# A change to a kernel

A Trainium2 kernel in Tile. Each change is traced through the code before it is run; then its result is given, and at the end why.

## The inputs

From the reference program:

~~~python
kernel_name = 'mk_conv_preact_d4_conv_nchw128_4a3cc7'
~~~

The reference program's inputs, by name, type and shape:

~~~text
x: float32 [8, 128, 64, 64]
L0_conv_conv_w: float32 [64, 64, 3, 3]
L0_conv_conv_b: float32 [64]
L0_conv_expand_w: float32 [64, 128]
L0_conv_concat_w: float32 [128, 64]
L0_conv_concat_b: float32 [64]
L0_conv_ln_g: float32 [64]
L0_conv_ln_b: float32 [64]
L0_conv_in_w: float32 [64, 256]
L0_conv_in_b: float32 [256]
L0_conv_conv1d_w: float32 [3, 128]
L0_conv_conv1d_b: float32 [128]
L0_conv_xproj_w: float32 [128, 36]
L0_conv_dt_w: float32 [4, 128]
L0_conv_dt_b: float32 [128]
L0_conv_A_log: float32 [128, 16]
L0_conv_D_ssm: float32 [128]
L0_conv_out_w: float32 [128, 64]
L0_conv_out_b: float32 [64]
L1_conv_w_down: float32 [128, 128, 9]
L1_conv_w_up: float32 [128, 128, 9]
L1_conv_w_right: float32 [128, 128, 9]
L1_conv_w_left: float32 [128, 128, 9]
L2_conv_w1: float32 [128, 128, 5, 1]
L2_conv_w3: float32 [128, 1, 3, 1]
L2_conv_w4: float32 [128, 3, 1, 8]
L3_conv_offset_w: float32 [27, 128, 3, 3]
L3_conv_offset_b: float32 [27]
L3_conv_dcn_w: float32 [128, 128, 3, 3]
L3_conv_dcn_b: float32 [128]
L3_conv_gamma: float32 [128]
L3_conv_beta: float32 [128]
~~~

## The kernel

This version passes the check below. Parts that the changes do not touch are left out, as marked.

~~~python
from contextlib import ExitStack
import numpy as np
import concourse.bass as bass
import concourse.tile as tile
from concourse import mybir
from concourse._compat import with_exitstack
from concourse.masks import make_identity
F32 = mybir.dt.float32
I32 = mybir.dt.int32
AF = mybir.ActivationFunctionType
ALU = mybir.AluOpType
PSUM = bass.MemoryType.PSUM
DRAM = bass.MemoryType.DRAM
P = 128
B, C, H, W = 8, 128, 64, 64
HW = H * W
NB2 = B // 2
GC, D, DI, N, R, KC = 64, 64, 128, 16, 4, 3
T = 512
TR = T // W
NCH = HW // T
KK = 9
SIDE = H + 3
NT = HW // P
@with_exitstack
def conv_preact_kernel(ctx: ExitStack, tc: tile.TileContext, a: dict, out: bass.AP):
    nc = tc.nc
# ... lines 28 to 34 stand in the diff
    make_identity(nc, ident)
    gmat = const.tile([P, P], F32, name="gmat")
    nc.gpsimd.memset(gmat, 0.25)
    gview = gmat.rearrange("p (g q) -> p g q", q=4)
    nc.gpsimd.affine_select(
        out=gview, in_=gview, pattern=[[-4, 32], [0, 4]], compare_op=ALU.is_ge,
        fill=0.0, base=0, channel_multiplier=1,
    )
    nc.gpsimd.affine_select(
        out=gview, in_=gview, pattern=[[4, 32], [0, 4]], compare_op=ALU.is_ge,
        fill=0.0, base=3, channel_multiplier=-1,
# ... lines 46 to 54 stand in the diff
    def group_stats(src, psum, tag):
        st = small.tile([P, 8, 6], F32, name="gn_st")
        for i in range(8):
            nc.vector.bn_stats(st[:, i, :], src[:, i * 512 : (i + 1) * 512])
        mv = small.tile([P, 2], F32, name="gn_mv")
        nc.vector.bn_aggr(mv, st.rearrange("p a s -> p (a s)"))
        ps = psum.tile([P, 512], F32, tag=tag, name="gn_ps")
        nc.tensor.matmul(ps[:, 0:1], lhsT=gmat, rhs=mv[:, 0:1], start=True, stop=True)
        gm = small.tile([P, 1], F32, name="gn_mean")
        nc.vector.tensor_copy(gm, ps[:, 0:1])
        dm = small.tile([P, 1], F32, name="gn_dm")
        nc.vector.tensor_sub(dm, mv[:, 0:1], gm)
        vv = small.tile([P, 1], F32, name="gn_vv")
        nc.vector.scalar_tensor_tensor(vv, dm, dm, mv[:, 1:2], ALU.mult, ALU.add)
        nc.tensor.matmul(ps[:, 1:2], lhsT=gmat, rhs=vv, start=True, stop=True)
        sd = small.tile([P, 1], F32, name="gn_sd")
        nc.scalar.activation(sd, ps[:, 1:2], AF.Sqrt, bias=eps)
        rs = small.tile([P, 1], F32, name="gn_rs")
        nc.vector.reciprocal(rs, sd)
# ... lines 74 to 249 stand in the diff
    with ExitStack() as ctx:
        wp = ctx.enter_context(tc.tile_pool(name="l1w", bufs=1))
        pp = ctx.enter_context(tc.tile_pool(name="l1ps", bufs=2, space=PSUM))
        for name in ("w_down", "w_up", "w_right", "w_left"):
            w = wp.tile([P, K, P], F32, name=name)
            nc.sync.dma_start(w, a[name])
            if name in ("w_down", "w_up"):
                views = [v.rearrange("p b (h w) -> p b h w", w=W) for v in X]
            else:
                views = [v.rearrange("p b (h w) -> p b w h", w=W) for v in X]
            reverse = name in ("w_up", "w_left")
            for s in range(1, H):
                cur = H - 1 - s if reverse else s
                prev = cur + 1 if reverse else cur - 1
                for i, v in enumerate(views):
                    ps = pp.tile([P, NB2, W], F32, tag=f"ps{i}", name=f"ps{i}")
                    for k in [PAD] + [k for k in range(K) if k != PAD]:
                        c0, c1 = max(0, PAD - k), min(W, W + PAD - k)
                        nc.tensor.matmul(
                            ps[:, :, c0:c1],
                            lhsT=w[:, k, :],
                            rhs=v[:, :, prev, c0 + k - PAD : c1 + k - PAD],
                            start=(k == PAD),
                            stop=(k == K - 1),
                        )
                    nc.vector.scalar_tensor_tensor(
                        v[:, :, cur, :], ps, 0.0, v[:, :, cur, :], ALU.max, ALU.add
                    )
def layer2_and_samples(tc, a, ident, slot, x1d, x3d, tables, group_stats, rows):
    nc = tc.nc
    with ExitStack() as ctx:
        wp = ctx.enter_context(tc.tile_pool(name="l2w", bufs=1))
        w2 = ctx.enter_context(tc.tile_pool(name="l2", bufs=2))
        pp = ctx.enter_context(tc.tile_pool(name="l2ps", bufs=4, space=PSUM))
        po = ctx.enter_context(tc.tile_pool(name="l2om", bufs=1, space=PSUM))
        w1 = wp.tile([P, 5, P], F32, name="w1")
        nc.sync.dma_start(w1, a["w1"])
        w3 = wp.tile([P, 3], F32, name="w3")
        nc.sync.dma_start(w3, a["w3"])
        w4s = wp.tile([P, 3, 8], F32, name="w4s")
        nc.sync.dma_start(w4s, a["w4"])
        w4 = wp.tile([P, 3, P], F32, name="w4")
        for k in range(3):
            nc.vector.tensor_copy(
                w4[:, k, :].rearrange("p (i g) -> p i g", g=8),
                w4s[:, k, :].unsqueeze(1).to_broadcast([P, 16, 8]),
            )
        offw = wp.tile([P, KK, 3 * KK], F32, name="offw")
        nc.sync.dma_start(offw, a["offset_w"])
        offb = wp.tile([3 * KK, 1], F32, name="offb")
        nc.sync.dma_start(offb, a["offset_b"])
        base_i = wp.tile([P, NT, 3, 3, 2], I32, name="base_i")
        for half in range(2):
            sl = slice(half * 64, half * 64 + 64)
            nc.gpsimd.iota(
                base_i[sl, :, :, :, 0], pattern=[[2, NT], [1, 3], [0, 3]],
                base=half - 1, channel_multiplier=0,
            )
            nc.gpsimd.iota(
                base_i[sl, :, :, :, 1], pattern=[[0, NT], [0, 3], [1, 3]],
                base=-1, channel_multiplier=1,
            )
        base = wp.tile([P, NT, 2 * KK], F32, name="base")
        nc.vector.tensor_copy(base, base_i.rearrange("p t i j c -> p t (i j c)"))
        zero = wp.tile([SIDE, 2, C], F32, name="zero")
        nc.gpsimd.memset(zero, 0.0)
        for b in range(B):
            tab = tables[b].rearrange("(y x) (q c) -> x y q c", x=SIDE, c=C)
            for q in range(4):
                gone = []
                for d in (q // 2, q % 2):
                    gone.append([(0, 2 - d), (2 - d + H, SIDE)])
                for y0, y1 in gone[0]:
                    nc.sync.dma_start(tab[:, y0:y1, q, :], zero[:, 0 : y1 - y0, :])
                yv = slice(2 - q // 2, 2 - q // 2 + H)
                for x0, x1 in gone[1]:
                    nc.sync.dma_start(
                        tab[x0:x1, yv, q, :].rearrange("x y c -> y x c"),
                        zero[0:H, 0 : x1 - x0, :],
                    )
        t1 = wp.tile([P, H + 2, W], F32, name="t1")
        nc.gpsimd.memset(t1, 0.0)
        for b in range(B):
            xb = slot(b)
            x3b = rows(xb)
            for q in range(NCH):
                s = slice(q * T, q * T + T)
                x1 = w2.tile([P, T], F32, name="x1")
                nc.sync.dma_start(x1, x1d[b][:, s])
                nc.gpsimd.tensor_add(xb[:, s], xb[:, s], x1)
            gm, rs = group_stats(xb, pp, "ps")
            xf = w2.tile([P, HW], F32, tag="xn", name="xn2", bufs=1)
            nc.vector.tensor_scalar(xf, xb, gm, rs, ALU.subtract, ALU.mult)
            xn = rows(xf)
            for g in range(NCH):
                r0 = g * TR
                ps = pp.tile([P, TR, W], F32, tag="ps", name="ps_t1")
                for k in (2, 0, 1, 3, 4):
                    o0, o1 = max(0, 2 - k - r0), min(TR, H + 2 - k - r0)
# ... lines 349 to 357 left out
            for g in range(NCH):
                r0 = g * TR
# ... lines 360 to 366 left out
                ps = pp.tile([P, TR, W], F32, tag="ps", name="ps_t4")
                for k in (1, 0, 2):
                    dx = 2 * (k - 1)
                    c0, c1 = max(0, -dx), min(W, W - dx)
# ... lines 371 to 378 left out
                xg = x3b[:, r0 : r0 + TR, :]
                nc.gpsimd.tensor_add(xg, xg, t3)
            nc.sync.dma_start(x3d[b], xb)
            gm, rs = group_stats(xb, pp, "ps")
            xf = w2.tile([P, HW], F32, tag="xn", name="xn3", bufs=1)
            nc.vector.tensor_scalar(xf, xb, gm, rs, ALU.subtract, ALU.mult)
            xn = rows(xf)
            tab = tables[b].rearrange("(y x) (q c) -> x y q c", x=SIDE, c=C)
            for t0 in range(0, NT, 4):
                ps = pp.tile([P, 4, P], F32, tag="ps", name="ps_tok")
# ... lines 389 to 393 left out
                for q in range(4):
                    dy, dx = q // 2, q % 2
# ... lines 396 to 403 left out
            for g in range(NCH):
                r0 = g * TR
                ps = pp.tile([P, TR, W], F32, tag="ps", name="ps_off")[0 : 3 * KK]
                for k in [4] + [k for k in range(KK) if k != 4]:
                    dy, dx = k // 3 - 1, k % 3 - 1
                    o0, o1 = max(0, -(r0 + dy)), min(TR, H - r0 - dy)
                    c0, c1 = max(0, -dx), min(W, W - dx)
# ... lines 411 to 450 left out
            mask = w2.tile([P, NT, KK], F32, name="mask", bufs=1)
# ... lines 452 to 462 left out
def layer3(tc, a, ident, eps, slot, x3d, tables, y_out):
    nc = tc.nc
    PAIR = 2
    G3, WT = 3, 8
    with ExitStack() as ctx:
        wp = ctx.enter_context(tc.tile_pool(name="l3w", bufs=1))
# ... lines 469 to 474 left out
        st = wp.tile([P, B * NCH, 6], F32, name="bn_st")
        with tc.tile_pool(name="l3m", bufs=1) as mp, tc.tile_pool(name="l3", bufs=2) as w2, tc.tile_pool(
            name="l3ps", bufs=2, space=PSUM
        ) as pp, tc.tile_pool(name="l3pr", bufs=1, space=PSUM) as pr_pool:
# ... lines 479 to 488 left out
            def sample(b, t, k0, wps, samp, col):
                idx, _ = views[b]
                got = w2.tile([P, G3, 4, C], F32, name="got", bufs=7)
                for k in range(G3):
                    nc.gpsimd.indirect_dma_start(
# ... lines 494 to 496 left out
                        in_offset=bass.IndirectOffsetOnAxis(ap=idx[:, t, k0 + k : k0 + k + 1], axis=0),
                    )
                prod = pr_pool.tile([P, 2, T], F32, name="prod")
                prod = prod[:, :, 0 : G3 * C].rearrange("p q (k c) -> p k q c", c=C)
                def weights(q0):
                    w = wps[:, t % WT, k0 : k0 + G3, q0 : q0 + 2]
                    return w.unsqueeze(3).to_broadcast([P, G3, 2, C])
# ... lines 504 to 507 left out
                ps = pp.tile([P, G3, P], F32, name="ps_s")
                for k in range(G3):
                    for q in range(2):
                        nc.tensor.matmul(
                            ps[:, k, :], lhsT=got[:, k, q, :], rhs=ident, start=(q == 0), stop=(q == 1)
                        )
                nc.scalar.copy(samp[:, k0 : k0 + G3, col : col + P], ps)
            def convolve(b, t0, samp):
                ps = pp.tile([P, PAIR * P], F32, name="ps_o")
                for k in range(KK):
                    nc.tensor.matmul(
                        ps, lhsT=dcn_w[:, k, :], rhs=samp[:, k, :], start=(k == 0), stop=(k == KK - 1)
                    )
                nc.scalar.activation(
                    slot(b)[:, t0 * P : (t0 + PAIR) * P], ps, AF.Identity, bias=dcn_b
                )
            with tc.manual_schedule():
# ... lines 525 to 527 left out
                for b in range(B):
                    _, wgt = views[b]
                    for t0 in range(0, NT, PAIR):
                        if t0 == NT // 2 and b + 1 < B:
                            begin(b + 1)
                        if t0 % WT == 0:
                            wps = pp.tile([P, WT, KK, 4], F32, name="wps")
                            nc.scalar.copy(wps, wgt[:, t0 : t0 + WT, :, :])
                        samp = w2.tile([P, KK, PAIR * P], F32, name="samp")
                        for j in range(PAIR):
                            for k0 in range(0, KK, G3):
                                sample(b, t0 + j, k0, wps, samp, j * P)
                                for work in later.pop(step, ()):
                                    work()
                                step += 1
                        later.setdefault(step + 1, []).append(
                            lambda b=b, t0=t0, samp=samp: convolve(b, t0, samp)
                        )
                        if (t0 + PAIR) * P % T == 0:
                            g = (t0 + PAIR) * P // T - 1
                            later.setdefault(step + 4, []).append(
                                lambda b=b, g=g: nc.vector.bn_stats(
                                    st[:, b * NCH + g, :], slot(b)[:, g * T : (g + 1) * T]
# ... lines 551 to 555 left out
        mv = wp.tile([P, 2], F32, name="bn_mv")
        nc.vector.bn_aggr(mv, st.rearrange("p a s -> p (a s)"))
        sc = wp.tile([P, 1], F32, name="bn_sc")
        nc.scalar.activation(sc, mv[:, 1:2], AF.Sqrt, bias=eps)
        nc.vector.reciprocal(sc, sc)
        nc.vector.tensor_mul(sc, sc, gamma)
        with tc.tile_pool(name="l3e", bufs=4) as ep:
            E = 2 * T
            for b in range(B):
                for g in range(HW // E):
                    s = slice(g * E, (g + 1) * E)
                    x3 = ep.tile([P, E], F32, name="x3")
                    nc.sync.dma_start(x3, x3d[b][:, s])
                    v = slot(b)[:, s]
                    nc.vector.tensor_scalar(v, v, mv[:, 0:1], sc, ALU.subtract, ALU.mult)
                    nc.scalar.activation(v, v, AF.Identity, bias=beta)
                    nc.vector.scalar_tensor_tensor(v, v, 0.1, v, ALU.mult, ALU.max)
                    nc.gpsimd.tensor_add(x3, x3, v)
                    nc.scalar.dma_start(y_out[b][:, s], x3)
def layouts(i):
    col = lambda v: v.reshape(-1, 1)
    return {
# ... lines 578 to 593 stand in the diff
        "D_ssm": col(i["L0_conv_D_ssm"]),
        "out_w": i["L0_conv_out_w"],
        "out_b": col(i["L0_conv_out_b"]),
        "w_down": i["L1_conv_w_down"].transpose(1, 2, 0),
        "w_up": i["L1_conv_w_up"].transpose(1, 2, 0),
        "w_right": i["L1_conv_w_right"].transpose(1, 2, 0),
        "w_left": i["L1_conv_w_left"].transpose(1, 2, 0),
        "w1": i["L2_conv_w1"].reshape(C, C, 5).transpose(1, 2, 0),
        "w3": i["L2_conv_w3"].reshape(C, 3),
        "w4": i["L2_conv_w4"].reshape(C, 3, 8),
        "offset_w": i["L3_conv_offset_w"].reshape(3 * KK, C, KK).transpose(1, 2, 0),
        "offset_b": col(i["L3_conv_offset_b"]),
        "dcn_w": i["L3_conv_dcn_w"].reshape(C, C, KK).transpose(1, 2, 0),
        "dcn_b": col(i["L3_conv_dcn_b"]),
        "gamma": col(i["L3_conv_gamma"]),
        "beta": col(i["L3_conv_beta"]),
    }
def kernel(**inputs):
    import concourse.bacc as _bacc
    from concourse.bass_utils import run_bass_kernel_spmd as _run
    nc = _bacc.Bacc("TRN2", target_bir_lowering=False, num_devices=1)
    arrays, args = {}, {}
    for name, v in layouts({k: np.asarray(v) for k, v in inputs.items()}).items():
        v = np.ascontiguousarray(v)
        arrays[f"in_{name}"] = v
        args[name] = nc.dram_tensor(f"in_{name}", v.shape, mybir.dt.from_np(v.dtype), kind="ExternalInput").ap()
    out = nc.dram_tensor("out", (B, C, H, W), F32, kind="ExternalOutput").ap()
# ... lines 621 to 623 left out
~~~

## The check

Each version is built for the chip and then run in the instruction-level simulator with its race detector on. The run must end, and the outputs must be finite and agree with the reference within bounds. A version can fail by a data race, a semaphore race, a deadlock, NaN or inf, wrong values, a read of memory that it has not written, or a refusal by the build. The simulator fills memory that was never written with NaN and refuses most reads of bytes that still belong to an earlier tile. Tile gives a tile its slot at its first write; tiles of one tag take their slots in the order in which the code first writes them, while other ready work may be reordered; a deadlock over slots is found when the kernel is built.

## Change 1, to the kernel above

~~~diff
--- before.py
+++ after.py
@@ -28,7 +28,6 @@
     x_in = a["x"].rearrange("b c h w -> b c (h w)")
     y_out = out.rearrange("b c h w -> b c (h w)")
     const = ctx.enter_context(tc.tile_pool(name="const", bufs=1))
-    big = ctx.enter_context(tc.tile_pool(name="big", bufs=1))
     small = ctx.enter_context(tc.tile_pool(name="small", bufs=2))
     dram = ctx.enter_context(tc.tile_pool(name="dram", bufs=1, space=DRAM))
     ident = const.tile([P, P], F32, name="ident")
@@ -46,9 +45,6 @@
     )
     eps = const.tile([P, 1], F32, name="eps")
     nc.gpsimd.memset(eps, 1e-5)
-    X = [big.tile([P, NB2, HW], F32, name=f"X{i}") for i in range(2)]
-    def slot(b):
-        return X[b // NB2][:, b % NB2, :]
     x1d = [dram.tile([C, HW], F32, name=f"x1d{b}") for b in range(B)]
     x3d = [dram.tile([C, HW], F32, name=f"x3d{b}") for b in range(B)]
     tables = [dram.tile([SIDE * SIDE, 4 * C], F32, name=f"table{b}") for b in range(B)]
@@ -74,176 +70,438 @@
         return gm, rs
     def rows(ap):
         return ap.rearrange("p (r w) -> p r w", w=W)
+    norm1 = const.tile([P, B, 2], F32, name="norm1")
+    layer0(tc, a, ident, gmat, x_in, x1d, norm1)
+    big = ctx.enter_context(tc.tile_pool(name="big", bufs=1))
+    X = [big.tile([P, NB2, HW], F32, name=f"X{i}") for i in range(2)]
+    def slot(b):
+        return X[b // NB2][:, b % NB2, :]
     for b in range(B):
-        nc.sync.dma_start(slot(b), x_in[b])
-    layer0(tc, a, slot, x1d, group_stats, rows)
+        nc.sync.dma_start(slot(b), x1d[b])
+        nc.vector.tensor_scalar(
+            slot(b), slot(b), norm1[:, b, 0:1], norm1[:, b, 1:2], ALU.subtract, ALU.mult
+        )
     layer1(tc, a, X)
     layer2_and_samples(tc, a, ident, slot, x1d, x3d, tables, group_stats, rows)
     layer3(tc, a, ident, eps, slot, x3d, tables, y_out)
-def layer0(tc, a, slot, x1d, group_stats, rows):
+def layer0(tc, a, ident, gmat, x_in, x1d, norm1):
     nc = tc.nc
+    CH = 2 * T
+    CR = CH // W
+    NCK = HW // CH
     with ExitStack() as ctx:
         wp = ctx.enter_context(tc.tile_pool(name="l0w", bufs=1))
         w2 = ctx.enter_context(tc.tile_pool(name="l0", bufs=2))
-        pb = ctx.enter_context(tc.tile_pool(name="l0bc", bufs=4, space=PSUM))
-        pm = ctx.enter_context(tc.tile_pool(name="l0ps", bufs=4, space=PSUM))
-        def load(name, shape, src):
+        pbc = ctx.enter_context(tc.tile_pool(name="l0bc", bufs=2, space=PSUM))
+        py = ctx.enter_context(tc.tile_pool(name="l0y", bufs=1, space=PSUM))
+        pcv = ctx.enter_context(tc.tile_pool(name="l0cv", bufs=2, space=PSUM))
+        pg = ctx.enter_context(tc.tile_pool(name="l0g", bufs=1, space=PSUM))
+        def load(name, shape, *parts):
             t = wp.tile(shape, F32, name=name)
-            nc.sync.dma_start(t, src)
+            for sl, src in parts:
+                nc.sync.dma_start(t[sl], src)
             return t
-        expand_w = load("expand_w", [D, 2 * D], a["expand_w"])
-        concat_w = load("concat_w", [2 * D, D], a["concat_w"])
-        in_w = load("in_w", [D, 2 * DI], a["in_w"])
-        xproj_w = load("xproj_w", [DI, R + 2 * N], a["xproj_w"])
-        dt_w = load("dt_w", [R, DI], a["dt_w"])
-        concat_b = load("concat_b", [D, 1], a["concat_b"])
-        ln_g = load("ln_g", [D, 1], a["ln_g"])
-        ln_b = load("ln_b", [D, 1], a["ln_b"])
-        in_b = load("in_b", [DI, 2], a["in_b"])
-        c1_w = load("c1_w", [DI, KC], a["conv1d_w"])
-        c1_b = load("c1_b", [DI, 1], a["conv1d_b"])
-        dt_b = load("dt_b", [DI, 1], a["dt_b"])
-        d_ssm = load("d_ssm", [DI, 1], a["D_ssm"])
-        a_neg = load("a_neg", [DI, N], a["A_log"])
-        nc.scalar.activation(a_neg, a_neg, AF.Exp)
-        nc.vector.tensor_scalar_mul(a_neg, a_neg, -1.0)
-        eps64 = wp.tile([D, 1], F32, name="eps64")
-        nc.gpsimd.memset(eps64, 1e-5)
-        conv = wp.tile([P, 9, P], F32, name="conv")
-        nc.gpsimd.memset(conv, 0.0)
-        nc.sync.dma_start(conv[GC:P, :, GC:P], a["conv_w"])
-        out_w = wp.tile([DI, P], F32, name="out_w")
-        nc.gpsimd.memset(out_w, 0.0)
-        nc.sync.dma_start(out_w[:, 0:D], a["out_w"])
-        eye = wp.tile([D, P], F32, name="eye")
-        nc.gpsimd.memset(eye, 1.0)
-        nc.gpsimd.affine_select(
-            out=eye, in_=eye, pattern=[[-1, P]], compare_op=ALU.is_equal,
-            fill=0.0, base=0, channel_multiplier=1,
-        )
-        bias = wp.tile([P, 1], F32, name="bias")
-        nc.sync.dma_start(bias[0:D, :], a["out_b"])
-        nc.sync.dma_start(bias[GC:P, :], a["conv_b"])
-        avg = wp.tile([D, D], F32, name="avg")
-        nc.gpsimd.memset(avg, 1.0 / D)
-        def product(lhsT, rhs, m=P):
-            ps = pm.tile([P, T], F32, tag="ps", name="ps")
-            nc.tensor.matmul(ps[0:m, :], lhsT=lhsT, rhs=rhs, start=True, stop=True)
-            return ps[0:m, :]
-        for b in range(B):
-            xb = slot(b)
-            gm, rs = group_stats(xb, pm, "ps")
-            xn_old = xs_old = carry_old = None
-            for g in range(NCH):
-                r0 = g * TR
-                xn = w2.tile([P, TR + 2, W], F32, name="xn")
-                if g:
-                    nc.gpsimd.tensor_copy(xn[:, 0, :], xn_old[:, TR, :])
-                n_rows = TR + (g < NCH - 1)
-                nc.vector.tensor_scalar(
-                    xn[:, 1 : 1 + n_rows, :], rows(xb)[:, r0 : r0 + n_rows, :], gm, rs,
-                    ALU.subtract, ALU.mult,
+        ALL, LO, HI = slice(0, P), slice(0, 64), slice(64, P)
+        both = lambda src: ((LO, src), (HI, src))
+        expand_t = load("expand_t", [P, D], (ALL, a["expand_t"]))
+        concat_w = load("concat_w", [P, D], (ALL, a["concat_w"]))
+        in_w = load("in_w", [P, 2 * DI], *both(a["in_w"]))
+        xproj_w = load("xproj_w", [DI, R + 2 * N], (ALL, a["xproj_w"]))
+        xdt_t = load("xdt_t", [R, DI], (slice(0, R), a["xdt_t"]))
+        dt_w = load("dt_w", [R, DI], (slice(0, R), a["dt_w"]))
+        concat_b = load("concat_b", [P, 1], *both(a["concat_b"]))
+        ln_g = load("ln_g", [P, 1], *both(a["ln_g"]))
+        ln_b = load("ln_b", [P, 1], *both(a["ln_b"]))
+        in_b = load("in_b", [DI, 2], (ALL, a["in_b"]))
+        c1_w = load("c1_w", [DI, KC], (ALL, a["conv1d_w"]))
+        c1_rows = load("c1_rows", [P, KC * DI], (ALL, a["conv1d_rows"].to_broadcast([P, KC * DI])))
+        c1_b = load("c1_b", [DI, 1], (ALL, a["conv1d_b"]))
+        dt_b = load("dt_b", [DI, 1], (ALL, a["dt_b"]))
+        d_ssm = load("d_ssm", [DI, 1], (ALL, a["D_ssm"]))
+        a_neg = load("a_neg", [DI, N], (ALL, a["A_log"]))
+        conv = load("conv", [P, 9, GC], (HI, a["conv_w"]))
+        out_w = load("out_w", [DI, D], (ALL, a["out_w"]))
+        out_b = load("out_b", [P, 1], *both(a["out_b"]))
+        bias = [
+            load("bias0", [P, 1], (HI, a["conv_b"])),
+            load("bias1", [P, 1], (LO, a["conv_b"])),
+        ]
+        with tc.manual_schedule():
+            nc.scalar.preload_act_table_set("natural_log_exp_and_others")
+            nc.vector.tensor_add(bias[0][LO], out_b[LO], concat_b[LO])
+            nc.vector.tensor_add(bias[1][HI], out_b[HI], concat_b[HI])
+            eps = wp.tile([P, 1], F32, name="eps0")
+            nc.gpsimd.memset(eps, 1e-5)
+            def ps_g(name):
+                return pg.tile([P, T], F32, tag="g", name=name)
+            avg = wp.tile([P, P], F32, name="avg")
+            nc.gpsimd.memset(avg, 0.0)
+            nc.gpsimd.memset(avg[LO, 0:D], 1.0 / D)
+            nc.gpsimd.memset(avg[HI, D:P], 1.0 / D)
+            ps = ps_g("ps_ec")
+            nc.tensor.matmul(ps[LO, 0:D], lhsT=expand_t, rhs=concat_w, start=True, stop=True)
+            ec = wp.tile([D, D], F32, name="ec")
+            nc.vector.tensor_copy(ec, ps[LO, 0:D])
+            row = wp.tile([D, 1], F32, name="row")
+            nc.vector.reduce_sum(row, ec, axis=mybir.AxisListType.X)
+            nc.vector.tensor_scalar_mul(row, row, -1.0 / D)
+            ecc = wp.tile([D, D], F32, name="ecc")
+            nc.vector.tensor_scalar_add(ecc, ec, row)
+            ps = ps_g("ps_cb")
+            nc.tensor.matmul(ps[:, 0:1], lhsT=avg, rhs=concat_b, start=True, stop=True)
+            cbc = wp.tile([P, 1], F32, name="cbc")
+            nc.vector.tensor_sub(cbc, concat_b, ps[:, 0:1])
+            ps = ps_g("ps_ib")
+            for i in range(2):
+                nc.tensor.matmul(
+                    ps[:, i : i + 1], lhsT=in_w[LO, i * DI : (i + 1) * DI], rhs=ln_b[LO], start=True, stop=True
                 )
-                mid = xn[:, 1 : 1 + TR, :].rearrange("p r w -> p (r w)")
-                ex = w2.tile([2 * D, T], F32, tag="tmp", name="ex", bufs=6)
-                nc.scalar.copy(ex, product(expand_w, mid[0:GC, :]))
-                t = w2.tile([D, T], F32, name="t")
-                nc.scalar.activation(t, product(concat_w, ex, D), AF.Identity, bias=concat_b)
-                tcen = w2.tile([D, T], F32, tag="tmp", name="tcen", bufs=6)
-                nc.vector.tensor_sub(tcen, t, product(avg, t, D))
-                sq = w2.tile([D, T], F32, tag="tmp", name="sq", bufs=6)
-                nc.gpsimd.tensor_mul(sq, tcen, tcen)
-                sd = w2.tile([D, T], F32, tag="tmp", name="sd", bufs=6)
-                nc.scalar.activation(sd, product(avg, sq, D), AF.Sqrt, bias=eps64)
-                nc.vector.reciprocal(sd, sd)
-                tn = w2.tile([D, T], F32, tag="tmp", name="tn", bufs=6)
-                nc.gpsimd.tensor_mul(tn, tcen, sd)
-                nc.gpsimd.tensor_scalar(tn, tn, ln_g, ln_b, ALU.mult, ALU.add)
-                xs = w2.tile([DI, KC - 1 + T], F32, name="xs")
-                if g:
-                    nc.gpsimd.tensor_copy(xs[:, 0 : KC - 1], xs_old[:, T : T + KC - 1])
-                else:
-                    nc.gpsimd.memset(xs[:, 0 : KC - 1], 0.0)
-                nc.scalar.activation(
-                    xs[:, KC - 1 :], product(in_w[:, 0:DI], tn), AF.Identity, bias=in_b[:, 0:1]
+            nc.vector.tensor_add(in_b, in_b, ps[:, 0:2])
+            nc.vector.tensor_scalar_mul(in_w, in_w, ln_g)
+            w_k = wp.tile([P, KC, DI], F32, name="w_k")
+            nc.vector.tensor_mul(
+                w_k, c1_rows.rearrange("p (k i) -> p k i", i=DI), in_w[:, 0:DI].unsqueeze(1).to_broadcast([P, KC, DI])
+            )
+            b_xc = wp.tile([DI, KC], F32, name="b_xc")
+            nc.vector.tensor_copy(b_xc[:, 0:1], c1_w[:, 2:3])
+            for i in (1, 2):
+                nc.vector.tensor_add(b_xc[:, i : i + 1], b_xc[:, i - 1 : i], c1_w[:, 2 - i : 3 - i])
+            nc.vector.tensor_scalar(b_xc, b_xc, in_b[:, 0:1], c1_b, ALU.mult, ALU.add)
+            ps = ps_g("ps_dt")
+            nc.tensor.matmul(ps[:, 0:DI], lhsT=xdt_t, rhs=dt_w, start=True, stop=True)
+            w_dt = wp.tile([DI, DI], F32, name="w_dt")
+            nc.vector.tensor_copy(w_dt, ps[:, 0:DI])
+            w_bc = wp.tile([DI, 2, 8, N], F32, name="w_bc")
+            for i in range(2):
+                nc.vector.tensor_copy(
+                    w_bc[:, i], xproj_w[:, R + i * N : R + (i + 1) * N].unsqueeze(1).to_broadcast([DI, 8, N])
                 )
-                zs = w2.tile([DI, T], F32, name="zs")
-                nc.scalar.activation(zs, product(in_w[:, DI:], tn), AF.Silu, bias=in_b[:, 1:2])
-                xc = w2.tile([DI, T], F32, name="xc")
-                acc = w2.tile([DI, T], F32, tag="tmp", name="acc", bufs=6)
-                nc.vector.tensor_scalar(
-                    acc, xs[:, 0:T], c1_w[:, 0:1], c1_b, ALU.mult, ALU.add
+            nc.scalar.activation(a_neg, a_neg, AF.Exp)
+            nc.vector.tensor_scalar_mul(a_neg, a_neg, -1.0)
+            quad = wp.tile([P, 32], F32, name="quad")
+            nc.vector.tensor_copy(quad, ident[:, 0:32])
+            for j in range(1, 4):
+                nc.vector.tensor_add(quad, quad, ident[:, 32 * j : 32 * j + 32])
+            m_u = wp.tile([P, 4, 8, N], F32, name="m_u")
+            nc.vector.tensor_copy(
+                m_u, quad.rearrange("p (r d) -> p r d", d=8).unsqueeze(3).to_broadcast([P, 4, 8, N])
+            )
+            m_dt = wp.tile([P, 4, 8, N], F32, name="m_dt")
+            nc.vector.tensor_mul(
+                m_dt, m_u, a_neg.unsqueeze(1).unsqueeze(1).to_broadcast([P, 4, 8, N])
+            )
+            m_y = wp.tile([P, 4, 32], F32, name="m_y")
+            nc.gpsimd.memset(m_y, 1.0)
+            nc.gpsimd.affine_select(
+                out=m_y, in_=m_y, pattern=[[128, 4], [-16, 32]], compare_op=ALU.is_ge,
+                fill=0.0, base=0, channel_multiplier=1,
+            )
+            nc.gpsimd.affine_select(
+                out=m_y, in_=m_y, pattern=[[-128, 4], [16, 32]], compare_op=ALU.is_ge,
+                fill=0.0, base=15, channel_multiplier=-1,
+            )
+            def norms(mv, gm, rs, name):
+                ps = ps_g("ps_gn")
+                nc.tensor.matmul(ps[:, 0:1], lhsT=gmat, rhs=mv[:, 0:1], start=True, stop=True)
+                nc.vector.tensor_copy(gm, ps[:, 0:1])
+                dm = w2.tile([P, 2], F32, name=f"{name}_dm")
+                nc.vector.tensor_sub(dm[:, 0:1], mv[:, 0:1], gm)
+                nc.vector.scalar_tensor_tensor(
+                    dm[:, 1:2], dm[:, 0:1], dm[:, 0:1], mv[:, 1:2], ALU.mult, ALU.add
                 )
-                for k in range(1, KC):
-                    nc.vector.scalar_tensor_tensor(
-                        acc, xs[:, k : k + T], c1_w[:, k : k + 1], acc, ALU.mult, ALU.add
-                    )
-                nc.scalar.activation(xc, acc, AF.Silu)
-                dtr = w2.tile([R, T], F32, name="dtr")
-                nc.scalar.copy(dtr, product(xproj_w[:, 0:R], xc, R))
-                pv = product(dt_w, dtr)
-                e = w2.tile([DI, T], F32, tag="tmp", name="e", bufs=6)
-                nc.scalar.activation(e, pv, AF.Abs, bias=dt_b)
-                nc.scalar.activation(e, e, AF.Exp, scale=-1.0)
-                dt = w2.tile([DI, T], F32, name="dt")
-                nc.vector.tensor_scalar(dt, pv, dt_b, 0.0, ALU.add, ALU.max)
-                lost = w2.tile([DI, T], F32, tag="tmp", name="lost", bufs=6)
-                nc.vector.tensor_scalar(lost, e, 1.0, 1.0, ALU.add, ALU.subtract)
-                nc.gpsimd.tensor_sub(lost, e, lost)
-                nc.scalar.activation(e, e, AF.Ln, bias=1.0)
-                nc.gpsimd.tensor_add(e, e, lost)
-                nc.gpsimd.tensor_add(dt, dt, e)
-                u = w2.tile([DI, T], F32, name="u")
-                nc.gpsimd.tensor_mul(u, dt, xc)
-                y = w2.tile([DI, T], F32, name="y")
-                carry = w2.tile([DI, N], F32, name="carry")
-                for n in range(N):
-                    col_b, col_c = (
-                        xproj_w[:, i : i + 1].to_broadcast([DI, DI]) for i in (R + n, R + N + n)
-                    )
-                    da = w2.tile([DI, T], F32, name="da", bufs=3)
-                    nc.scalar.activation(da, dt, AF.Exp, scale=a_neg[:, n : n + 1])
-                    bn = pb.tile([DI, T], F32, tag="bc", name="bn")
-                    nc.tensor.matmul(bn, lhsT=col_b, rhs=xc, start=True, stop=True)
-                    cn = pb.tile([DI, T], F32, tag="bc", name="cn")
-                    nc.tensor.matmul(cn, lhsT=col_c, rhs=xc, start=True, stop=True)
-                    h = w2.tile([DI, T], F32, name="h", bufs=4)
-                    nc.vector.tensor_mul(h, u, bn)
+                ps = ps_g("ps_gv")
+                nc.tensor.matmul(ps[:, 0:1], lhsT=gmat, rhs=dm[:, 1:2], start=True, stop=True)
+                nc.scalar.activation(dm[:, 0:1], ps[:, 0:1], AF.Ln, bias=eps)
+                nc.scalar.activation(rs, dm[:, 0:1], AF.Exp, scale=-0.5)
+            total = B * NCK
+            norm0 = {}
+            S = {}
+            events = {}
+            def at(when, what):
+                events.setdefault(when, []).append(what)
+            def plan_stats(b, t0):
+                st = w2.tile([P, 8, 6], F32, name="st0")
+                def part(i):
+                    xs = w2.tile([P, T], F32, name="x_st")
+                    nc.sync.dma_start(xs, x_in[b][:, i * T : (i + 1) * T])
+                    at_next = lambda: nc.vector.bn_stats(st[:, i, :], xs)
+                    return at_next
+                def done():
+                    mv = w2.tile([P, 2], F32, name="mv0")
+                    nc.vector.bn_aggr(mv, st.rearrange("p a s -> p (a s)"))
+                    gm = w2.tile([P, 1], F32, name="gm0")
+                    rs = w2.tile([P, 1], F32, name="rs0")
+                    norms(mv, gm, rs, "n0")
+                    norm0[b] = gm, rs
+                for i in range(8):
+                    box = {}
+                    at(t0 + 2 * i, lambda i=i, box=box: box.update(f=part(i)))
+                    at(t0 + 2 * i + 3, lambda box=box: box["f"]())
+                at(t0 + 19, done)
+            def plan_chunk(c):
+                b, g = c // NCK, c % NCK
+                r0 = g * CR
+                t0 = 16 * c
+                s = S[c] = {}
+                lo, hi = max(0, r0 - 1), min(H, r0 + CR + 1)
+                first = lo - (r0 - 1)
+                n_rows = hi - lo
+                def load_x():
+                    s["xr"] = w2.tile([P, CR + 2, W], F32, name="xr", bufs=4)
+                    nc.sync.dma_start(
+                        s["xr"][:, first : first + n_rows, :], x_in[b].rearrange("p (r w) -> p r w", w=W)[:, lo:hi, :]
+                    )
+                def normalize():
+                    gm, rs = norm0[b]
+                    s["xn"] = w2.tile([P, CR + 2, W], F32, name="xn", bufs=4)
+                    sl = slice(first, first + n_rows)
+                    nc.vector.tensor_scalar(s["xn"][:, sl, :], s["xr"][:, sl, :], gm, rs, ALU.subtract, ALU.mult)
+                def half_x(h, rows=LO):
+                    return s["xn"][rows, 1 + 8 * h : 9 + 8 * h, :].rearrange("p r w -> p (r w)")
+                def t_product():
+                    s["ps_t"] = ps_g("ps_t")
+                    for h, sl in enumerate((LO, HI)):
+                        nc.tensor.matmul(s["ps_t"][sl, :], lhsT=ecc, rhs=half_x(h), start=True, stop=True)
+                def t_square():
+                    s["tc"] = w2.tile([P, T], F32, name="tcen")
+                    s["sq"] = w2.tile([P, T], F32, name="sq")
+                    nc.scalar.activation(s["sq"], s["ps_t"], AF.Square, bias=cbc)
+                    nc.scalar.activation(s["tc"], s["ps_t"], AF.Identity, bias=cbc)
+                def t_var():
+                    s["ps_v"] = ps_g("ps_var")
+                    nc.tensor.matmul(s["ps_v"], lhsT=avg, rhs=s["sq"], start=True, stop=True)
+                def t_rs():
+                    nc.scalar.activation(s["sq"], s["ps_v"], AF.Ln, bias=eps)
+                    nc.scalar.activation(s["sq"], s["sq"], AF.Exp, scale=-0.5)
+                def t_norm():
+                    q = s["q"] = w2.tile([P, KC - 1 + T], F32, name="q")
+                    if g == 0:
+                        nc.gpsimd.memset(q[LO, 0 : KC - 1], 0.0)
+                    nc.gpsimd.tensor_mul(q[:, KC - 1 :], s["tc"], s["sq"])
+                def t_edge():
+                    q = s["q"]
+                    if g:
+                        nc.scalar.copy(q[LO, 0 : KC - 1], S[c - 1]["q"][HI, T:])
+                    nc.scalar.copy(q[HI, 0 : KC - 1], q[LO, T:])
+                def xs_product():
+                    q = s["q"]
+                    s["ps_x"] = [pcv.tile([P, T], F32, tag="cv", name="ps_x") for _ in range(2)]
+                    for k in range(KC):
+                        for h, sl in enumerate((LO, HI)):
+                            nc.tensor.matmul(
+                                s["ps_x"][h], lhsT=w_k[sl, k, :], rhs=q[sl, k : k + T],
+                                start=(k == 0), stop=(k == KC - 1),
+                            )
+                def z_product():
+                    q = s["q"]
+                    s["ps_z"] = [pcv.tile([P, T], F32, tag="cv", name="ps_z") for _ in range(2)]
+                    for h, sl in enumerate((LO, HI)):
+                        nc.tensor.matmul(
+                            s["ps_z"][h], lhsT=in_w[sl, DI:], rhs=q[sl, KC - 1 :], start=True, stop=True
+                        )
+                def xs_silu():
+                    xc = s["xc"] = w2.tile([DI, 2, T], F32, name="xc", bufs=3)
+                    for h in range(2):
+                        ps = s["ps_x"][h]
+                        edge = KC - 1 if g == 0 and h == 0 else 0
+                        nc.scalar.activation(xc[:, h, edge:], ps[:, edge:], AF.Silu, bias=b_xc[:, 2:3])
+                        for i in range(edge):
+                            nc.scalar.activation(
+                                xc[:, h, i : i + 1], ps[:, i : i + 1], AF.Silu, bias=b_xc[:, i : i + 1]
+                            )
+                def z_silu():
+                    zs = s["zs"] = w2.tile([DI, 2, T], F32, name="zs", bufs=3)
+                    for h in range(2):
+                        nc.scalar.activation(zs[:, h], s["ps_z"][h], AF.Silu, bias=in_b[:, 1:2])
+                    nc.scalar.preload_act_table_set("natural_log_exp_and_others")
+                def v_product(h):
+                    s["ps_dt"] = ps_g("ps_v")
+                    nc.tensor.matmul(s["ps_dt"], lhsT=w_dt, rhs=s["xc"][:, h], start=True, stop=True)
+                def v_exp(h):
+                    e = s["e", h] = w2.tile([DI, T], F32, name="e")
+                    rv = s["rv", h] = w2.tile([DI, T], F32, name="rv")
+                    ln = s["ln", h] = w2.tile([DI, T], F32, name="ln")
+                    nc.scalar.activation(e, s["ps_dt"], AF.Abs, bias=dt_b)
+                    nc.scalar.activation(rv, s["ps_dt"], AF.Relu, bias=dt_b)
+                    nc.scalar.activation(e, e, AF.Exp, scale=-1.0)
+                    nc.scalar.activation(ln, e, AF.Ln, bias=1.0)
+                def v_round(h):
+                    w = s["w", h] = w2.tile([DI, T], F32, name="w")
+                    nc.vector.tensor_scalar(w, s["e", h], 1.0, 1.0, ALU.add, ALU.subtract)
+                def v_sum(h):
+                    if h == 0:
+                        s["dt"] = w2.tile([DI, 2, T], F32, name="dt")
+                        s["u"] = w2.tile([DI, 2, T], F32, name="u")
+                    e, w = s["e", h], s["w", h]
+                    nc.gpsimd.tensor_sub(w, e, w)
+                    nc.gpsimd.tensor_add(w, w, s["ln", h])
+                    nc.gpsimd.tensor_add(s["dt"][:, h], w, s["rv", h])
+                    nc.gpsimd.tensor_mul(s["u"][:, h], s["dt"][:, h], s["xc"][:, h])
+                def bc_product(i, h):
+                    s["ps_bc"] = ps_g("ps_bc")
+                    nc.tensor.matmul(
+                        s["ps_bc"], lhsT=w_bc[:, i].rearrange("p d n -> p (d n)"), rhs=s["xc"][:, h],
+                        start=True, stop=True,
+                    )
+                def bc_copy(i, h):
+                    if i == 0:
+                        s["bc", h] = w2.tile([P, 2, T], F32, name="bc")
+                    nc.scalar.copy(s["bc", h][:, i], s["ps_bc"])
+                def y_gate(h):
+                    y = s["y", h] = w2.tile([DI, T], F32, name="y", bufs=3)
+                    nc.vector.scalar_tensor_tensor(y, s["xc"][:, h], d_ssm, s["ps_y", h], ALU.mult, ALU.add)
+                def y_mul(h):
+                    y = s["y", h]
+                    nc.gpsimd.tensor_mul(y, y, s["zs"][:, h])
+                taps = [4] + [k for k in range(9) if k != 4]
+                def conv_taps(ks):
+                    if 4 in ks:
+                        s["ps_c"] = [pcv.tile([P, T], F32, tag="cv", name="ps_c") for _ in range(2)]
+                        for h, sl in enumerate((LO, HI)):
+                            nc.tensor.matmul(s["ps_c"][h][sl], lhsT=ec, rhs=half_x(h), start=True, stop=False)
+                    for k in ks:
+                        dy, dx = k // 3 - 1, k % 3 - 1
+                        for h, sl in enumerate((HI, LO)):
+                            q0 = r0 + 8 * h
+                            o0, o1 = max(0, -(q0 + dy)), min(TR, H - q0 - dy)
+                            c0, c1 = max(0, -dx), min(W, W - dx)
+                            nc.tensor.matmul(
+                                s["ps_c"][h].rearrange("p (r w) -> p r w", w=W)[sl, o0:o1, c0:c1],
+                                lhsT=conv[HI, k, :],
+                                rhs=s["xn"][HI, 1 + 8 * h + o0 + dy : 1 + 8 * h + o1 + dy, c0 + dx : c1 + dx],
+                                start=(k == 4), stop=(k == taps[-1]),
+                            )
+                def y_product():
+                    for h, sl in enumerate((LO, HI)):
+                        nc.tensor.matmul(s["ps_c"][h][sl], lhsT=out_w, rhs=s["y", h], start=False, stop=True)
+                def out_relu():
+                    res = s["res"] = w2.tile([P, 2, T], F32, name="res")
+                    ps = s["ps_c"]
+                    nc.scalar.activation(res[:, 0], ps[0], AF.Relu, bias=bias[0])
+                    nc.scalar.activation(res[HI, 1], ps[1][LO], AF.Relu, bias=bias[1][LO])
+                    nc.scalar.activation(res[LO, 1], ps[1][HI], AF.Relu, bias=bias[1][HI])
+                def out_add():
+                    res = s["res"]
+                    xr = s["xr"][:, 1 : 1 + CR, :].rearrange("p r w -> p (r w)")
+                    res = res.rearrange("p h t -> p (h t)")
+                    nc.gpsimd.tensor_add(res, res, xr)
+                    nc.sync.dma_start(x1d[b][:, g * CH : (g + 1) * CH], res)
+                def out_stats():
+                    if g == 0:
+                        s["st"] = w2.tile([P, 8, 6], F32, name="st1")
+                    else:
+                        s["st"] = S[c - 1]["st"]
+                    for h in range(2):
+                        nc.vector.bn_stats(s["st"][:, 2 * g + h, :], s["res"][:, h])
+                    if g == NCK - 1:
+                        mv = w2.tile([P, 2], F32, name="mv1")
+                        nc.vector.bn_aggr(mv, s["st"].rearrange("p a s -> p (a s)"))
+                        norms(mv, norm1[:, b, 0:1], norm1[:, b, 1:2], "n1")
+                at(t0 - 33, load_x)
+                at(t0 - 29, normalize)
+                at(t0 - 26, t_product)
+                at(t0 - 25, t_square)
+                at(t0 - 24, t_var)
+                at(t0 - 23, t_rs)
+                at(t0 - 22, t_norm)
+                at(t0 - 20, t_edge)
+                at(t0 - 15, xs_product)
+                at(t0 - 14, xs_silu)
+                at(t0 - 14, z_product)
+                at(t0 - 14, z_silu)
+                for h in range(2):
+                    at(t0 - 12 + h, lambda h=h: v_product(h))
+                    at(t0 - 11 + h, lambda h=h: v_exp(h))
+                    at(t0 - 10 + h, lambda h=h: v_round(h))
+                    at(t0 - 9 + 2 * h, lambda h=h: v_sum(h))
+                for i, h in ((0, 0), (1, 0), (0, 1), (1, 1)):
+                    when = t0 - 5 + 2 * h + i
+                    at(when, lambda i=i, h=h: bc_product(i, h))
+                    at(when + 1, lambda i=i, h=h: bc_copy(i, h))
+                for h in range(2):
+                    at(t0 + 8 * h + 10, lambda h=h: y_gate(h))
+                    at(t0 + 8 * h + 11, lambda h=h: y_mul(h))
+                for i, ks in enumerate((taps[0:1], taps[1:3], taps[3:5], taps[5:7], taps[7:9])):
+                    at(t0 + 22 + i, lambda ks=ks: conv_taps(ks))
+                at(t0 + 26, y_product)
+                at(t0 + 27, out_relu)
+                at(t0 + 28, out_add)
+                at(t0 + 31, out_stats)
+            def where(i):
+                return i // 16, i // 8 % 2, i // 2 % 4, 2 * (i % 2)
+            steps = {}
+            def spread(i, mask, src):
+                c, h, r, j0 = where(i)
+                for j in (0, 1):
+                    q = slice(32 * (j0 + j), 32 * (j0 + j) + 32)
+                    nc.tensor.matmul(
+                        steps[i]["bc"][:, j, :],
+                        lhsT=mask[q, r].rearrange("p d n -> p (d n)"),
+                        rhs=S[c][src][q, h, :],
+                        start=True, stop=True,
+                    )
+            def step_decay(i):
+                steps[i] = {"bc": pbc.tile([P, 2, T], F32, name="bc_ps")}
+                spread(i, m_dt, "dt")
+                da = steps[i]["da"] = w2.tile([P, 2, T], F32, name="da")
+                nc.scalar.activation(da, steps[i]["bc"], AF.Exp)
+            def step_scan(i):
+                c, h, r, j0 = where(i)
+                s, st = S[c], steps[i]
+                if r == 0 and j0 == 0:
+                    s["carry", h] = w2.tile([P, 4, 4], F32, name="carry")
+                nc.vector.tensor_mul(
+                    st["bc"], st["bc"], s["bc", h][:, 0].unsqueeze(1).to_broadcast([P, 2, T])
+                )
+                hb = st["hb"] = w2.tile([P, 2, T], F32, name="hb", bufs=5)
+                for j in (0, 1):
+                    if h:
+                        start = s["carry", 0][:, r, j0 + j : j0 + j + 1]
+                    elif c % NCK:
+                        start = S[c - 1]["carry", 1][:, r, j0 + j : j0 + j + 1]
+                    else:
+                        start = 0.0
                     nc.vector.tensor_tensor_scan(
-                        h, da, h, carry_old[:, n : n + 1] if g else 0.0, ALU.mult, ALU.add
-                    )
-                    nc.gpsimd.tensor_copy(carry[:, n : n + 1], h[:, T - 1 : T])
-                    if n:
-                        nc.vector.tensor_mul(h, h, cn)
-                        nc.gpsimd.tensor_add(y, y, h)
-                    else:
-                        nc.vector.tensor_mul(y, h, cn)
-                nc.vector.scalar_tensor_tensor(y, xc, d_ssm, y, ALU.mult, ALU.add)
-                nc.gpsimd.tensor_mul(y, y, zs)
-                ps = pm.tile([P, T], F32, tag="ps", name="ps_out")
-                ps3 = rows(ps)
-                taps = [4] + [k for k in range(9) if k != 4]
-                for k in taps:
-                    dy, dx = k // 3 - 1, k % 3 - 1
-                    o0, o1 = max(0, -(r0 + dy)), min(TR, H - r0 - dy)
-                    c0, c1 = max(0, -dx), min(W, W - dx)
+                        hb[:, j, :], st["da"][:, j, :], st["bc"][:, j, :], start, ALU.mult, ALU.add
+                    )
+            def step_carry(i):
+                c, h, r, j0 = where(i)
+                nc.scalar.copy(S[c]["carry", h][:, r, j0 : j0 + 2], steps[i]["hb"][:, :, T - 1])
+            def step_weigh(i):
+                c, h, r, j0 = where(i)
+                hb = steps[i]["hb"]
+                nc.gpsimd.tensor_mul(hb, hb, S[c]["bc", h][:, 1].unsqueeze(1).to_broadcast([P, 2, T]))
+            def round_sum(i):
+                c, h, r, _ = where(i)
+                if r == 0:
+                    S[c]["ps_y", h] = py.tile([DI, T], F32, name="ps_y")
+                for j in range(4):
                     nc.tensor.matmul(
-                        ps3[:, o0:o1, c0:c1],
-                        lhsT=conv[:, k, :],
-                        rhs=xn[:, 1 + o0 + dy : 1 + o1 + dy, c0 + dx : c1 + dx],
-                        start=(k == 4),
-                        stop=False,
-                    )
-                nc.tensor.matmul(ps, lhsT=eye, rhs=t, start=False, stop=False)
-                nc.tensor.matmul(ps, lhsT=out_w, rhs=y, start=False, stop=True)
-                res = w2.tile([P, T], F32, name="res")
-                nc.scalar.activation(res, ps, AF.Relu, bias=bias)
-                xg = xb[:, g * T : (g + 1) * T]
-                nc.gpsimd.tensor_add(xg, xg, res)
-                xn_old, xs_old, carry_old = xn, xs, carry
-            nc.sync.dma_start(x1d[b], xb)
-            gm, rs = group_stats(xb, pm, "ps")
-            nc.vector.tensor_scalar(xb, xb, gm, rs, ALU.subtract, ALU.mult)
+                        S[c]["ps_y", h][32 * j : 32 * j + 32, :],
+                        lhsT=m_y[:, r, :],
+                        rhs=steps[i + j // 2]["hb"][:, j % 2, :],
+                        start=(r == 0), stop=(r == 3),
+                    )
+            n_steps = 16 * total
+            for c in range(total):
+                plan_chunk(c)
+                if c % NCK == 0:
+                    plan_stats(c // NCK, 16 * c - 33 - 20)
+            for i in range(min(events), n_steps + 40):
+                if 0 <= i + 1 < n_steps:
+                    step_decay(i + 1)
+                if 0 <= i - 1 < n_steps:
+                    step_carry(i - 1)
+                if 0 <= i + 1 < n_steps:
+                    spread(i + 1, m_u, "u")
+                if 0 <= i < n_steps:
+                    step_scan(i)
+                if 0 <= i - 1 < n_steps:
+                    step_weigh(i - 1)
+                for what in events.pop(i, ()):
+                    what()
+                if i % 2 and 0 <= i - 3 < n_steps:
+                    round_sum(i - 3)
 def layer1(tc, a, X):
     nc = tc.nc
     K, PAD = 9, 4
@@ -578,16 +836,18 @@
         "x": i["x"],
         "conv_w": i["L0_conv_conv_w"].transpose(1, 2, 3, 0).reshape(GC, 9, GC),
         "conv_b": col(i["L0_conv_conv_b"]),
-        "expand_w": i["L0_conv_expand_w"],
+        "expand_t": i["L0_conv_expand_w"].transpose(1, 0),
         "concat_w": i["L0_conv_concat_w"],
         "concat_b": col(i["L0_conv_concat_b"]),
         "ln_g": col(i["L0_conv_ln_g"]),
         "ln_b": col(i["L0_conv_ln_b"]),
         "in_w": i["L0_conv_in_w"],
         "in_b": i["L0_conv_in_b"].reshape(2, DI).transpose(1, 0),
+        "conv1d_rows": i["L0_conv_conv1d_w"].reshape(1, -1),
         "conv1d_w": i["L0_conv_conv1d_w"].transpose(1, 0),
         "conv1d_b": col(i["L0_conv_conv1d_b"]),
         "xproj_w": i["L0_conv_xproj_w"],
+        "xdt_t": i["L0_conv_xproj_w"][:, 0:R].transpose(1, 0),
         "dt_w": i["L0_conv_dt_w"],
         "dt_b": col(i["L0_conv_dt_b"]),
         "A_log": i["L0_conv_A_log"],
~~~

### Trace

1. Hunks in order.
 - `big`, `X` and `slot` move below `layer0`.
 - `norm1` [P, B, 2] is new, and `X` is now reloaded from `x1d`.
 - `layer0` is rewritten. Its PSUM pools are `l0bc` (2 × 2 banks), `l0y` (1), `l0cv` (2, tag `cv`) and `l0g` (1, tag `g`), 8 banks in all. Its body runs under `tc.manual_schedule()` from a table of timed events.
 - `layouts` gains `expand_t`, `conv1d_rows` and `xdt_t`.

2. Space. The working set of `w2`: `xr` and `xn` 18432 B each, `xc` and `zs` 12 KiB each, `e`/`rv`/`ln`/`w` 16 KiB, `dt`/`u` 16 KiB, `hb` 20 KiB, the rest about 58 KiB. Weights add under 20 KiB. That is roughly 180 KiB, below the 208 KiB the Trainium skill gives as usable. `X` (128 KiB) is opened after the `layer0` pools close. Space closes.

3. Unwritten bytes. `conv` is loaded only in HI and read only as `conv[HI, k, :]`. `bias[0][LO]` and `bias[1][HI]` come from the two `tensor_add` lines and the other halves from `load`. `q[LO, 0:2]` comes from the memset when `g == 0` and otherwise from the previous chunk's `q[HI, T:]`. `q[HI, 0:2]` comes from `q[LO, T:]`. Rows of `xn` outside the image are skipped by `o0, o1`. Closed.

4. Row tiles sharing a bank. `spread` uses 32-row tiles, but each `j` writes its own bank of `[P, 2, T]`. With two `pbc` slots, step i and step i+2 have the same `j0`, so a bank keeps its row tile. `xs_product` and `z_product` use one tile per half. In `conv_taps`, `ec` from LO rows writes `ps_c[0][LO]`, while `conv[HI]` writes `ps_c[0][HI]`. These are different quadrants with separate accumulation flags. `y_product` adds to the quadrants `ec` opened, with 128 rows. The measured row-tile error in the Trainium skill's PSUM page is for one bank × quadrant, but the vendor text there says one bank, so some doubt stays.

5. Tag `cv`, two slots, modulo 16. `ps_x` is written at 1 and read at 2; `ps_z` is written and read at 2; `ps_c` runs from 6 (t0+22) to 11 (t0+27). No overlap. Closed.

6. `py`, one slot. For h=0 the last `round_sum` (index t0+6) is issued at t0+9 and `y_gate` at t0+10. The next first write, index t0+8, comes at t0+11. Closed.

7. Long-lived SBUF tiles. `xr` lives from t0-33 to t0+28, and the tile four chunks on is loaded at t0+31. `xn` ends at t0+26 against t0+35. `xc` ends at t0+18 against t0+34. `x_st` part i is read at 2i+3 and part i+2 is loaded at 2i+4. The `carry` of h=1 is read to t0+23 and replaced from t0+25.
 `bc` has two slots. Chunk c's h=1 tile is first written at t0-2, while chunk c-1's h=1 tile is read until `step_weigh(t0-1)` at i = t0. Is that a cycle? That reader needs `da` and the `u` spread of step t0-1, both issued at i = t0-2 ahead of the events. So DVE and Pool can go on while ACT waits: a stall if each engine keeps its own order, not a cycle.

8. Tag `g`, one slot, so every user must be read before the next user's first write. The regular users modulo 16, within the list order of `events`:
 - `v_product(0)` at 4. At 5, `v_exp(0)` is appended before `v_product(1)`. At 6, `v_exp(1)` of chunk c stands before `t_product` of chunk c+1.
 - `t_square` at 7, `t_var` at 8, `t_rs` at 9.
 - `bc_product` at 11, 12, 13 and 14; `bc_copy` at 12, 13, 14 and 15, each copy appended before the next product.
 These close.

9. The irregular users of `g` are the two calls of `norms`, which write `ps_gn` and `ps_gv`. Where does `done` fall? `plan_stats(c // NCK, 16 * c - 33 - 20)` with c = 4 gives t0 = 11, and `at(t0 + 19, done)` gives step 30. Chunk 2 has t0 = 32. For (i, h) = (1, 1), `when = t0 - 5 + 2 * h + i` = 30, so its `bc_product` is at 30 and its `bc_copy` at 31.
 Chunk 2 was planned before `plan_stats(1, ...)`, so the list at step 30 holds `bc_copy(0,1)`, `bc_product(1,1)`, and later `done`. `ps_gn` is therefore written while `ps_bc` holds the only slot and still has its reader ahead, in step 31.

10. Can that wait be met? The chain is as follows.
 - The `ps_gn` matmul needs the slot, which is released after `nc.scalar.copy(s["bc", h][:, i], s["ps_bc"])` of step 31.
 - That copy sits on ACT behind `done`'s own `nc.scalar.activation(dm[:, 0:1], ps[:, 0:1], AF.Ln, bias=eps)`.
 - The `Ln` waits for the `ps_gv` matmul, which needs `dm[:, 1:2]`, which needs `gm`, which needs the `ps_gn` matmul.
 With ACT in coded order this is a cycle: copy after Ln, Ln after `ps_gv`, `ps_gv` after `ps_gn`, `ps_gn` after copy. Unlike step 7, the wanted reader lies behind an instruction of the same engine that needs the slot.

11. Would reordering break it? If ACT could take the step-31 copy before `Ln`, the cycle would vanish, since the copy needs only `bc_product(1,1)`. The block stands inside `with tc.manual_schedule():`, and its event table is meaningful only if coded order is kept. The name and the usage point to order being held.

12. The second call. `out_stats` of chunk 3 (g = 3, t0 = 48) runs at step 79. Chunk 5 (t0 = 80) has `bc_product(1,1)` at 78 and `bc_copy(1,1)` at 79. Chunk 3's event was appended first, so `norms(..., "n1")` precedes the copy in step 79. The same cycle arises again. For b = 0, `done` falls at -34, where no chunk has a `bc` product, so the first conflict is at step 30.

13. Remaining places. `ecc` subtracts each row mean of `ec`, which centres the product; `cbc` matches it. `b_xc` columns 0 and 1 serve the first two positions, where fewer taps are live. `m_u` selects d = 8r + d' inside each 32-row strip, and `m_y` gathers 16 rows per channel at offset 8r. The arithmetic is consistent.

14. Weighing. Values, space and initialisation hold. The single `g` slot is asked for by `norms` before the pending `bc_copy`, at step 30 and again at step 79, and both close a cycle through ACT in coded order. The forecast is a slot deadlock found by the build. The remaining doubt is whether the scheduler may lift the copy ahead.

Verdict before the run: it deadlocks (chance of passing: 27 in 100).

### Result

The version deadlocked.

~~~text
DeadlockException: Deadlock detected!
Tile x_st_750 (needed by I-751, InstDMACopy from kernel.py::226) is waiting for a slot of tag 'x_st' (without tag= or offset=, a tile's tag is its name) of pool 'l0' (bufs=2); all of that tag's slots are held by x_st_668, x_st_708.
Tile bc_687 (needed by I-688, InstTensorCopy from kernel.py::349) is waiting for a slot of tag 'bc' (without tag= or offset=, a tile's tag is its name) of pool 'l0' (bufs=2); all of that tag's slots are held by bc_368, bc_646.
Tile ps_bc_689 (needed by I-690, InstMatmult from kernel.py::342) is waiting for a slot of tag 'g' of pool 'l0g' (bufs=1); all of that tag's slots are held by ps_bc_666.
If the tiles on a line above must be live at the same time, raise bufs= for their tag or give some of them another tag.
  line 881, in kernel: with tile.TileContext(nc) as tc:
~~~

## Trying a fix

The ring turns on tag `bc`, at step 14. `bc_368` is chunk 0's h=1 tile, `bc_646` chunk 1's h=0, and `bc_687`, in `bc_copy(0, 1)`, needs a third. `bc_368` is last read by `step_weigh(15)`, which overwrites `hb` in place, so it follows `step_carry(15)`, an ACT copy behind `bc_687`'s own copy. Trace step 7 missed this read. `ps_bc_666` waits for that copy and holds `g` against `ps_bc_689`; `x_st_750` only follows, since `bn_stats` of `x_st_668` stands behind the stalled `step_scan(16)`. The change's two default slots set it off. A third slot reuses chunk 0's h=0 tile, done at step 8. Steps 9 to 12 name a separate ring on `g`: `norms` must fall after the last `bc_copy`, at 16c, before `normalize`.

~~~diff
--- before.py
+++ after.py
@@ -238,5 +238,5 @@
                     at(t0 + 2 * i, lambda i=i, box=box: box.update(f=part(i)))
                     at(t0 + 2 * i + 3, lambda box=box: box["f"]())
-                at(t0 + 19, done)
+                at(t0 + 21, done)
             def plan_chunk(c):
                 b, g = c // NCK, c % NCK
@@ -346,5 +346,5 @@
                 def bc_copy(i, h):
                     if i == 0:
-                        s["bc", h] = w2.tile([P, 2, T], F32, name="bc")
+                        s["bc", h] = w2.tile([P, 2, T], F32, name="bc", bufs=3)
                     nc.scalar.copy(s["bc", h][:, i], s["ps_bc"])
                 def y_gate(h):
@@ -427,5 +427,5 @@
                 at(t0 + 27, out_relu)
                 at(t0 + 28, out_add)
-                at(t0 + 31, out_stats)
+                at(t0 + 32, out_stats)
             def where(i):
                 return i // 16, i // 8 % 2, i // 2 % 4, 2 * (i % 2)
~~~

With three `bc` slots, each new tile follows the last read of the one it replaces. `done` moves to 32, before `normalize` at 35, and chunk 3's `out_stats` to 80, after the copy at 79; `g` is then free until 84. The last statistics fall at 528, below 552. The slot costs 4 KiB, leaving about 180 KiB in use. Remaining risk is in values, the activation set and row tiles, which no run has reached. Chance of passing: 84 in 100.

The patched version passed the check.

The run confirms that the build orders all instructions and that the outputs agree, in the simulator and not on a chip. The patch cures the fault at the cost of one 4 KiB slot. The two `norms` shifts were not run alone, so the `g` ring is not proven. "`norms` must fall after the last `bc_copy`, at 16c" is too narrow: by the event table `g` is also free at 16c + 1 to 3 and 16c + 10.

## Why change 1 failed

The rule comes from the event table and the result: under `tc.manual_schedule()` a slot may be asked for only where every remaining access to its old tile can finish without the waiting write itself and without any instruction that is queued behind it; work that stands ahead of that write on its engine does no harm. Before the change, tag `bc` was a PSUM tag with four slots, two per `n`. Both tiles were read within their own `n`, before any write that reused their slots, so coded order held no such wait.

On a chip. The build stops while the instructions are being ordered, so no program exists and nothing reaches a chip.

The trace in hindsight. The outcome was reached by a wrong cause: steps 9 to 12 chose tag `g`, but the build stopped at step 14 of the schedule. Step 7 of the trace found the right reader, then was false at "DVE and Pool can go on while ACT waits": it left out the ACT read that an in-place Pool multiply has to follow. Step 12's "the first conflict is at step 30" holds only for the calls of `norms`. Step 2's "the rest about 58 KiB" is about 46 KiB, small tiles apart: `da`, `bc` and `res` 8 each, `y` 6, `tcen`, `sq`, `q` and `x_st` about 4 each. Step 11 guessed what `manual_schedule` holds; the result bears out coded order on ACT. The `norms` cycles at 30 and 79 follow from the code but were not run alone; the patched version has neither, its calls falling at 32 and 80.

To carry over. When a hand-ordered schedule reuses a slot before its last reader is issued, follow that reader's own dependencies, in-place overwrites included, back to the engine of the waiting write: here a Pool multiply waited for an ACT copy queued behind that write.
